# A change to a kernel

A Trainium2 kernel in raw Bass. Each change is traced through the code before it is run; then its result is given, and at the end why.

## The inputs

From the reference program:

~~~python
kernel_name = 'mk_seq_postln_d1_jaxref_r8_41ce86'
_drawn_inputs = setup_inputs
def setup_inputs(seed: int=0):
    np.random.seed(seed)
    _w = jnp.asarray
    def _L0_attn_setup():
        import jax, jax.numpy as jnp
        import numpy as np
        HEADS = 16
        DIM_HEAD = 64
        B, T, C = (4, 256, 128)
        def apply_rope(x):
            d = x.shape[-1]
            seq_len = x.shape[1]
            inv_freq = 1.0 / 10000.0 ** (jnp.arange(0, d, 2, dtype=jnp.float32) / d)
            pos = jnp.arange(seq_len, dtype=jnp.float32)
            ang = pos[:, None] * inv_freq[None, :]
            sin = jnp.sin(ang)[None]
            cos = jnp.cos(ang)[None]
            x1, x2 = (x[..., 0::2], x[..., 1::2])
            rot = jnp.stack([x1 * cos - x2 * sin, x1 * sin + x2 * cos], axis=-1)
            return rot.reshape(x.shape)
        key = jax.random.key(seed)
        ks = jax.random.split(key, 6)
        inner = HEADS * DIM_HEAD
        w = 0.02
        return {'x': jax.random.normal(ks[0], (B, T, C), dtype=jnp.float32), 'Wq': jax.random.normal(ks[1], (C, inner), dtype=jnp.float32) * w, 'Wk': jax.random.normal(ks[2], (C, inner), dtype=jnp.float32) * w, 'Wv': jax.random.normal(ks[3], (C, inner), dtype=jnp.float32) * w, 'Wo': jax.random.normal(ks[4], (inner, C), dtype=jnp.float32) * w, 'bo': jnp.zeros((C,), dtype=jnp.float32)}
    _L0_attn_in = _L0_attn_setup()
    def _L0_ffn_setup():
        import jax, jax.numpy as jnp
        import numpy as np
        B, S, H, E, K, I = (4, 256, 128, 8, 2, 512)
        GATE_EPS = 1e-06
        LN_EPS = 1e-05
        key = jax.random.key(seed)
        k0, k1, k2, k3 = jax.random.split(key, 4)
        x = jax.random.normal(k0, (B, S, H), jnp.float32)
        gate_w = jax.random.normal(k1, (E, H), jnp.float32) * np.float32(np.sqrt(2.0 / (H + E)))
        expert_bias = jnp.zeros((E,), jnp.float32)
        w_up = jax.random.normal(k2, (E, I, H), jnp.float32) * np.float32(np.sqrt(2.0 / (H + I)))
        w_down = jax.random.normal(k3, (E, H, I), jnp.float32) * np.float32(np.sqrt(2.0 / (H + I)))
        return {'x': x, 'gate_w': gate_w, 'expert_bias': expert_bias, 'w_up': w_up, 'w_down': w_down}
    _L0_ffn_in = _L0_ffn_setup()
    _d = {'L0_attn_x': _L0_attn_in['x'], 'L0_attn_Wq': _L0_attn_in['Wq'], 'L0_attn_Wk': _L0_attn_in['Wk'], 'L0_attn_Wv': _L0_attn_in['Wv'], 'L0_attn_Wo': _L0_attn_in['Wo'], 'L0_attn_bo': _L0_attn_in['bo'], 'L0_ffn_gate_w': _L0_ffn_in['gate_w'], 'L0_ffn_expert_bias': _L0_ffn_in['expert_bias'], 'L0_ffn_w_up': _L0_ffn_in['w_up'], 'L0_ffn_w_down': _L0_ffn_in['w_down']}
    _x0 = _d['L0_attn_x']
    _d['L0_attn_x'] = jax.random.normal(jax.random.fold_in(jax.random.key(seed), 1), (8, 512, 128), dtype=_x0.dtype)
    del _x0
    return _d
def setup_inputs(seed=0):
    import zlib
    import numpy as np
    out = dict(_drawn_inputs(seed))
    spreads = {'L0_attn_bo': (0.0, 0.1), 'L0_ffn_expert_bias': (0.0, 0.1)}
    factors = {'L0_attn_Wq': 8.0, 'L0_attn_Wk': 8.0}
    for name, (base, spread) in spreads.items():
        noise = np.random.default_rng([zlib.crc32(name.encode()), seed]).standard_normal(out[name].shape)
        drawn = base * np.exp(spread * noise) if base else spread * noise
        out[name] = jnp.asarray(drawn.astype(out[name].dtype))
    for name, factor in factors.items():
        out[name] = (out[name] * factor).astype(out[name].dtype)
    return out
~~~

## The kernel

This version passes the check below. Parts that the changes do not touch are left out, as marked.

~~~python
import concourse.bass as bass
from concourse import mybir
from contextlib import ExitStack
F32 = mybir.dt.float32
ALU = mybir.AluOpType
ACT = mybir.ActivationFunctionType
AX = mybir.AxisListType
P = 128
B, T, C = 8, 512, 128
D = 64
HEADS = 16
PAIRS = HEADS // 2
E, I = 8, 512
QB = T // P
NT = B * QB
IB = I // P
UNITS = B * PAIRS
BLK = 2 * QB
ORDER = [(0, 3), (0, 1), (1, 3), (0, 2), (1, 2), (1, 1), (0, 0), (1, 0)]
LAG = 4
K = 2
TILES = (B * T * K + E * (P - 1)) // P + 1
TILES += -TILES % 4
REGION = B * T + P
SPARE = E * REGION
Y0 = TILES * P
ROW = C + 2
XT = 4
QJ, KJ, AJ, VJ, YJ = 1, 3, 4, 5, 7
LN_EPS = 1e-5
VAR, X1, LOGITS_READ, SHIFTED, CHOSEN, RANKS_READ, SLOTS, ROUTE = 3, 5, 6, 8, 23, 26, 34, 34
POOL_SET = 15
MAGIC = 1.5 * 2.0 ** 23
I32 = mybir.dt.int32
GATE_EPS = 1e-6
NEG = -3.0e38
HUGE = 3.0e38
def build_block(nc, xT_h, x_h, wqkv_h, wo_h, bo_h, cos_h, sin_h, gate_h, ebias_h, wup_h, wdown_h, xrows, yrows, out_h):
    ctx = ExitStack()
    with ctx:
        def sb(name, shape, dtype=F32):
            return ctx.enter_context(nc.sbuf_tensor(name, shape, dtype))
        def ps(name):
            return ctx.enter_context(nc.psum_tensor(name, [P, 512], F32))
        def sem(name):
            return ctx.enter_context(nc.semaphore(name))
        ident = sb("ident", [P, P])
        causal = sb("causal", [P, T])
        cos_t = sb("cos_t", [P, T])
        sin_t = sb("sin_t", [P, T])
        bo_t = sb("bo_t", [P, C])
        gate_t = sb("gate_t", [P, E])
        ebias_t = sb("ebias_t", [P, E])
# ... lines 54 to 58 left out
        tile_no = sb("tile_no", [1, TILES])
        eps_t = sb("eps_t", [P, 1])
        warm = sb("warm", [P, 1])
        region = sb("region", [P, E])
        pad_rows = sb("pad_rows", [P, ROW])
        x_acc = sb("x_acc", [P, NT, C])
        f_acc = sb("f_acc", [P, NT, C])
        xs = [sb(f"xs{i}", [P, T]) for i in range(2)]
        wqkv = [sb(f"wqkv{i}", [P, 3 * P]) for i in range(2)]
        wo = [sb(f"wo{i}", [P, C]) for i in range(2)]
        qT = [sb(f"qT{i}", [P, T]) for i in range(2)]
        kM = [sb(f"kM{i}", [P, 2, T]) for i in range(2)]
        V = [sb(f"V{i}", [P, QB, P]) for i in range(2)]
        PT = [sb(f"PT{i}", [P, 2, QB, T]) for i in range(2)]
        OT = [sb(f"OT{i}", [P, T]) for i in range(2)]
        Sm = [sb(f"Sm{i}", [P, T]) for i in range(4)]
        Pr = [sb(f"Pr{i}", [P, T]) for i in range(BLK)]
        q_cos, q_rot, k_cos, k_rot = (sb(n, [P, T]) for n in ("q_cos", "q_rot", "k_cos", "k_rot"))
        nmax = sb("nmax", [P, BLK])
        rsum = sb("rsum", [P, BLK])
        rinv = sb("rinv", [P, BLK])
        st = sb("st", [P, QB, 6])
        mv = sb("mv", [P, QB, 2])
# ... lines 82 to 101 left out
        wup = sb("wup", [P, E * I])
        wdown = sb("wdown", [P, E * IB, C])
        xt = [sb(f"xt{i}", [P, ROW]) for i in range(XT)]
        xT = [sb(f"xT{i}", [P, P]) for i in range(2)]
        w_tile = [sb(f"w_tile{i}", [P, I]) for i in range(2)]
        hT = [sb(f"hT{i}", [P, I]) for i in range(2)]
        ys = [sb(f"ys{i}", [P, C]) for i in range(XT)]
        y_row = [sb(f"y_row{i}", [P, 1], I32) for i in range(XT)]
        y_weight = [sb(f"y_weight{i}", [P, 1]) for i in range(XT)]
        st2 = sb("st2", [P, 2, NT, 6])
        mv2 = sb("mv2", [P, 2, NT, 2])
        sd2 = sb("sd2", [P, 2, NT])
        rstd2 = sb("rstd2", [P, 2, NT])
        shift2 = sb("shift2", [P, 2, NT])
        SB = [ps(f"SB{i}") for i in range(4)]
        TB = [ps("TB0"), ps("TB1")]
        AB = ps("AB")
        OB = ps("OB")
        XB, HB, FB = [AB, SB[3]], SB[0:2], [OB, SB[2]]
        consts_in = sem("consts_in")
        x_in = sem("x_in")
        xw_in = [sem("xw_in0"), sem("xw_in1")]
        wo_in = [sem("wo_in0"), sem("wo_in1")]
        pool_set = sem("pool_set")
        q_proj, k_proj, v_proj = sem("q_proj"), sem("k_proj"), sem("v_proj")
        q_read, k_read = sem("q_read"), sem("k_read")
        q_mul, k_mul = sem("q_mul"), sem("k_mul")
        q_ready, k_ready, v_ready = sem("q_ready"), sem("k_ready"), sem("v_ready")
# ... lines 130 to 172 left out
        def x_tile(b, i):
            return x_acc[:, bass.ds(b * QB + i, 1), :].rearrange("p a c -> p (a c)")
        def y_buf(b):
            flat = PT[b // 4][:, :, :, :].rearrange("p h b q -> p (h b q)")
            n = QB * K * C
            return flat[:, (b % 4) * n:(b % 4 + 1) * n].rearrange("p (t c) -> p t c", t=QB)
        block = ctx.enter_context(nc.Block())
        def wait(eng, semaphore, count):
            if not isinstance(count, int) or count > 0:
                eng.wait_ge(semaphore, count)
        def attention_units(eng, emit, peeled=PAIRS):
            for n in range(2):
                emit(n, n, n, 0, n == 0, False)
            with eng.Fori(1, PAIRS // 2) as t:
                for n in range(2):
                    emit(2 * t + n, n, None, 0, False, False)
            with eng.Fori(1, B - 1) as b:
                for n in range(peeled):
                    emit(PAIRS * b + n, n % 2, n, b, False, False)
                if peeled < PAIRS:
                    with eng.Fori(peeled // 2, PAIRS // 2) as t:
                        for n in range(2):
                            emit(PAIRS * b + 2 * t + n, n, None, b, False, False)
            for n in range(PAIRS):
                emit(PAIRS * (B - 1) + n, n % 2, n, B - 1, False, n == PAIRS - 1)
        def tiles(eng, emit):
            for n in range(XT):
                emit(n, n, n == 0, False)
# ... lines 201 to 205 left out
        def norm_order(delay):
            order_ = [nb for k in range(B + 2) for nb in (((1, k - delay), (0, k)) if delay == 2 else ((0, k), (1, k - delay)))]
            return [(n, b) for n, b in order_ if 0 <= b < B]
        def gathered(n, b):
            return norm_order(1).index((n, b)) + 1
        def scaled(n, b):
            return norm_order(2).index((n, b)) + 1
        @block.sync
        def _(sp):
            def load_xw(u, p):
                wait(sp, v_proj, u - 1)
                batch, pair = u // PAIRS, u % PAIRS
                sp.dma_start(xs[p][:, :], xT_h[:, bass.ds(batch * T, T)]).then_inc(xw_in[p], 16)
                sp.dma_start(wqkv[p][:, :], wqkv_h[bass.ds(pair, 1), :, :].rearrange("a c n -> c (a n)")).then_inc(xw_in[p], 16)
            def attention_loads(u, p, n, batch, first, last):
                if first:
                    load_xw(0, 0)
                    for dst, src in ((cos_t, cos_h), (sin_t, sin_h), (bo_t, bo_h), (gate_t, gate_h), (ebias_t, ebias_h)):
                        sp.dma_start(dst[:, :], src).then_inc(consts_in, 16)
                if not last:
                    load_xw(u + 1, 1 - p)
                wait(sp, y_done, u - 1)
                sp.dma_start(wo[p][:, :], wo_h[bass.ds((u % PAIRS) * P, P), :]).then_inc(wo_in[p], 16)
                if first:
                    sp.dma_start(x_acc[:, :, :], x_h.rearrange("(t p) c -> p t c", p=P)).then_inc(x_in, 16)
                if isinstance(u, int) and u == 1:
                    sp.dma_start(wup[:, :], wup_h).then_inc(w_in, 16)
                    sp.dma_start(wdown[:, :, :], wdown_h).then_inc(w_in, 16)
                    sp.wait_ge(pad_set, 1)
                    sp.dma_start(xrows[SPARE:SPARE + P, :], pad_rows[:, :]).then_inc(spare_sent, 16)
            attention_units(sp, attention_loads, peeled=0)
            sp.wait_ge(pads_ready, 1)
            for e in range(E):
                row = sp.value_load(pad_at[0:1, e:e + 1], min_val=0, max_val=SPARE)
                sp.dma_start(xrows[bass.ds(row, P), :], pad_rows[:, :]).then_inc(pads_sent, 16)
            sp.wait_ge(rows_sent, 16 * B * QB * K)
            sp.wait_ge(pads_sent, 16 * E)
            sp.wait_ge(spare_sent, 16)
            sp.wait_ge(tables_ready, 1)
            def tile_loads(t, s, first, last):
                wait(sp, x_tr, t - XT + 1)
                wait(sp, meta_taken, t - XT + 1)
                row = sp.value_load(tile_row[0:1, bass.ds(t, 1)], min_val=0, max_val=SPARE)
                sp.dma_start(xt[s][:, :], xrows[bass.ds(row, P), :]).then_inc(xt_in[s], 16)
            tiles(sp, tile_loads)
            for s in range(XT):
                sp.wait_ge(ys_sent[s], 16 * (TILES // XT))
            y_v = yrows[Y0:Y0 + B * T * K, :].rearrange("(t p k) c -> p t (k c)", p=P, k=K)
            for b in range(B):
                sp.dma_start(y_buf(b), y_v[:, QB * b:QB * b + QB, :]).then_inc(y_in[b], 16)
            out_v = out_h.rearrange("(t p) c -> p t c", p=P)
            for b in range(B):
                sp.wait_ge(normed2, scaled(1, b))
                sp.wait_ge(last_normed, b + 1)
                sp.dma_start(out_v[:, QB * b:QB * b + QB, :], f_acc[:, QB * b:QB * b + QB, :]).then_inc(out_sent, 16)
            sp.wait_ge(out_sent, 16 * B)
        @block.gpsimd
        def _(pool):
            for p in range(2):
                nc.gpsimd.memset(kM[p][:, :, :], 0.0).then_inc(pool_set, 1)
            nc.gpsimd.memset(ident[:, :], 0.0).then_inc(pool_set, 1)
            nc.gpsimd.memset(causal[:, :], 0.0).then_inc(pool_set, 1)
            nc.gpsimd.iota(order[:, :], pattern=[[-1, E]], base=E, channel_multiplier=0,
                           allow_small_or_imprecise_dtypes=True).then_inc(pool_set, 1)
            nc.gpsimd.memset(pad_rows[:, :], 0.0).then_inc(pad_set, 1)
            nc.gpsimd.memset(before_t[:, :], 1.0).then_inc(pool_set, 1)
            nc.gpsimd.memset(ones_t[:, :], 1.0).then_inc(pool_set, 1)
            for dst, pattern, base, step in (
                    (row_id[:, :, :], [[K * P, NT], [1, K]], Y0, K), (pad_id[:, :], [[P, TILES]], 0, 1),
                    (tile_no[:, :], [[1, TILES]], 0, 0),
                    (next_row[:, :], [[REGION, E]], 0, 0), (region[:, :], [[REGION, E]], 0, 0)):
                nc.gpsimd.iota(dst, pattern=pattern, base=base, channel_multiplier=step,
                               allow_small_or_imprecise_dtypes=True).then_inc(pool_set, 1)
            pool.wait_ge(pool_set, 12)
            nc.gpsimd.affine_select(out=before_t[:, :], in_=before_t[:, :], compare_op=ALU.is_gt, fill=0.0,
                                    base=0, pattern=[[1, P]], channel_multiplier=-1).then_inc(pool_set, 1)
            nc.gpsimd.affine_select(out=ident[:, :], in_=ident[:, :], compare_op=ALU.not_equal, fill=1.0,
                                    base=0, pattern=[[-1, P]], channel_multiplier=1).then_inc(pool_set, 1)
            nc.gpsimd.affine_select(out=causal[:, T - P:T], in_=causal[:, T - P:T], compare_op=ALU.is_ge, fill=NEG,
                                    base=0, pattern=[[-1, P]], channel_multiplier=1).then_inc(pool_set, 1)
            pool.wait_ge(consts_in, 16 * 5)
            def rotate(u, p):
                pool.wait_ge(q_read, u + 1)
                nc.gpsimd.tensor_tensor(q_rot[:, :], q_rot[:, :], sin_t[:, :], ALU.mult).then_inc(q_mul, 1)
                wait(pool, scored, BLK * (u - 1))
                pool.wait_ge(q_mul, u + 1)
                nc.gpsimd.tensor_tensor(qT[p][:, :], q_cos[:, :], q_rot[:, :], ALU.add).then_inc(q_ready, 1)
                if isinstance(u, int) and u == 0:
                    return
                pool.wait_ge(k_read, u + 1)
                nc.gpsimd.tensor_tensor(k_rot[:, :], k_rot[:, :], sin_t[:, :], ALU.mult).then_inc(k_mul, 1)
                pool.wait_ge(k_mul, u + 1)
                for h in range(2):
                    half = slice(D * h, D * h + D)
                    nc.gpsimd.tensor_tensor(kM[p][half, h, :], k_cos[half, :], k_rot[half, :], ALU.add).then_inc(k_ready, 1)
            def send_rows(b, choices):
                for i, k in choices:
                    nc.gpsimd.indirect_dma_start(
                        out=xrows, out_offset=bass.IndirectOffsetOnAxis(ap=slot[:, i, k:k + 1], axis=0),
                        in_=pay[:, i, k, :], in_offset=None).then_inc(rows_sent, 16)
            def rows_ready(b):
                pool.wait_ge(routed, ROUTE * b + SLOTS)
                pool.wait_ge(pay_ready, b + 1)
            all_rows = [(i, k) for i in range(QB) for k in range(K)]
            sends = {6: all_rows[0:4], 7: all_rows[4:8]}
            def attention(u, p, n, batch, first, last):
                route = n is not None and not (isinstance(batch, int) and batch == 0)
                if route and n == 6:
                    rows_ready(batch - 1)
                if route and n in (0, 7):
                    sent = {0: 0, 7: 4}[n]
                    wait(pool, rows_sent, 16 * (QB * K * (batch - 1) + sent))
                rotate(u, p)
                if route and n in sends:
                    pool.wait_ge(k_ready, 2 * u + 2)
                    pool.sem_inc(rows_turn, 1)
                    send_rows(batch - 1, sends[n])
            attention_units(pool, attention)
            pool.wait_ge(k_ready, 2 * UNITS)
            rows_ready(B - 1)
            send_rows(B - 1, all_rows)
            def send_y(t, s, first, last):
                pool.wait_ge(y_ready, t + 1)
                pool.sem_inc(y_turn, 1)
                nc.gpsimd.indirect_dma_start(
# ... lines 331 to 333 left out
            def sum_choices(b):
                y = y_buf(b)
                pool.wait_ge(y_in[b], 16)
                nc.gpsimd.tensor_tensor(f_acc[:, QB * b:QB * b + QB, :], y[:, :, 0:C], y[:, :, C:K * C],
                                        ALU.add).then_inc(y_summed, 1)
            def norm_last(b):
                i = QB * b + QB - 1
                pool.wait_ge(factors_ready, scaled(1, b))
                nc.gpsimd.tensor_scalar(f_acc[:, i, :], f_acc[:, i, :], mv2[:, 1, i, 0:1], rstd2[:, 1, i:i + 1],
                                        ALU.subtract, ALU.mult).then_inc(last_normed, 1)
            sum_choices(0)
            for k in range(1, B + 2):
                if k < B:
                    sum_choices(k)
                if k >= 2:
                    norm_last(k - 2)
        @block.tensor
        def _(pe):
            def project_q(u, p):
                pe.wait_ge(xw_in[p], 32 * (u // 2 + 1))
                wait(pe, v_ready, u)
                nc.tensor.matmul(AB[:, :], wqkv[p][:, 0:P], xs[p][:, :], start=True, stop=True).then_inc(q_proj, 1)
            def project_k(u, p, bank=AB):
                if bank is AB:
                    pe.wait_ge(q_read, u + 1)
                nc.tensor.matmul(bank[:, :], wqkv[p][:, P:2 * P], xs[p][:, :], start=True, stop=True).then_inc(k_proj, 1)
            def project_v(u, p, bank=AB):
                if bank is AB:
                    pe.wait_ge(k_read, u + 1)
                for kb in range(QB):
                    last = nc.tensor.matmul(bank[:, kb * P:kb * P + P], xs[p][:, kb * P:kb * P + P],
                                            wqkv[p][:, 2 * P:3 * P], start=True, stop=True)
                last.then_inc(v_proj, 1)
            def score(u, p, j):
                g, (h, qb) = BLK * u + j, ORDER[j]
                wait(pe, maxed, g - 3)
                nc.tensor.matmul(SB[j % 4][:, 0:(qb + 1) * P], qT[p][:, qb * P:qb * P + P], kM[p][:, h, 0:(qb + 1) * P],
                                 start=True, stop=True).then_inc(scored, 1)
            def transpose(u, p, j):
                g, qb = BLK * u + j, ORDER[j][1]
                pe.wait_ge(normed, g + 1)
                wait(pe, pt_ready, g - 1)
                for kb in range(qb + 1):
                    last = nc.tensor.transpose(TB[j % 2][:, kb * P:kb * P + P], Pr[j][:, kb * P:kb * P + P], ident[:, :])
                last.then_inc(transposed, 1)
            def attend(u, p, blocks):
                if blocks[0] == 0:
                    pe.wait_ge(pt_ready, BLK * (u + 1))
                    pe.wait_ge(v_ready, u + 1)
                    wait(pe, y_added, u)
                for kb in blocks:
                    for h in range(2):
                        last = nc.tensor.matmul(OB[D * h:D * h + D, kb * P:T], V[p][:, kb, D * h:D * h + D],
                                                PT[p][:, h, kb, kb * P:T], start=(kb == 0), stop=(kb == QB - 1))
                if blocks[-1] == QB - 1:
                    last.then_inc(pv_done, 1)
            def project_out(u, p):
                pe.wait_ge(wo_in[p], 16 * (u // 2 + 1))
                pe.wait_ge(o_ready, u + 1)
                for i in range(QB):
                    last = nc.tensor.matmul(OB[:, i * P:i * P + P], OT[p][:, i * P:i * P + P], wo[p][:, :],
                                            start=True, stop=True)
                last.then_inc(y_done, 1)
            def transpose_x1(b, outputs):
                pe.wait_ge(routed, ROUTE * b + X1)
                pe.wait_ge(y_added, outputs)
                for i in range(QB):
                    last = nc.tensor.transpose(OB[:, i * P:i * P + P], pay[:, i, 0, 0:C], ident[:, :])
                last.then_inc(x1_tr, 1)
# ... lines 403 to 408 left out
            def rank(b, outputs):
                pe.wait_ge(routed, ROUTE * b + CHOSEN)
                pe.wait_ge(y_added, outputs)
                flat = cc[:, :, :].rearrange("p n e -> p (n e)")
                nc.tensor.matmul(OB[:, 0:QB * E], before_t[:, :], flat, start=True, stop=True)
                nc.tensor.matmul(OB[:, QB * E:2 * QB * E], ones_t[:, :], flat, start=True, stop=True).then_inc(ranked, 1)
            def attention(u, p, n, batch, first, last):
                route = n is not None and not (isinstance(batch, int) and batch == 0)
                if first:
                    project_q(0, 0)
                    project_k(0, 0, SB[2])
                    project_v(0, 0, SB[3])
                    pe.wait_ge(pool_set, POOL_SET)
                pe.wait_ge(q_ready, u + 1)
                pe.wait_ge(k_ready, 2 * u + 2)
                for j in range(BLK):
                    if first and j == 3:
                        pe.wait_ge(v_ready, 1)
                    score(u, p, j)
                    if j >= LAG:
                        transpose(u, p, j - LAG)
                    elif not first:
                        transpose(u - 1, 1 - p, BLK + j - LAG)
                    if j == QJ and not last:
                        project_q(u + 1, 1 - p)
                    if j == KJ and not last:
                        project_k(u + 1, 1 - p)
                    if route and (n, j) == (2, 1):
                        transpose_x1(batch - 1, u - 1)
                    if route and (n, j) == (2, 3):
                        logits(batch - 1)
                    if route and (n, j) == (4, 1):
                        rank(batch - 1, u - 1)
                    if j == AJ and not first:
                        if route and n == 2:
                            pe.wait_ge(routed, ROUTE * (batch - 1) + LOGITS_READ)
                        if route and n == 4:
                            pe.wait_ge(routed, ROUTE * (batch - 1) + RANKS_READ)
                        attend(u - 1, 1 - p, [0])
                    if j == AJ + 1 and not first:
                        attend(u - 1, 1 - p, [1, 2, 3])
                    if j == VJ and not last:
                        project_v(u + 1, 1 - p)
                    if j == YJ and not first:
                        project_out(u - 1, 1 - p)
            attention_units(pe, attention)
            u = UNITS - 1
            for j in range(BLK - LAG, BLK):
                transpose(u, 1, j)
# ... lines 458 to 463 left out
            def transpose_x(t, s):
                p = s % 2
                pe.wait_ge(xt_in[s], 16 * (t // XT + 1))
                nc.tensor.transpose(XB[p][:, 0:P], xt[s][:, 0:C], ident[:, :]).then_inc(x_tr, 1)
            def up(t, s):
                p = s % 2
# ... lines 470 to 475 left out
            def down(t, s, e):
                p = s % 2
                pe.wait_ge(gelu_done, t + 1)
                wait(pe, y_ready, t - 1)
                for ib in range(IB):
                    last = nc.tensor.matmul(FB[p][:, 0:C], hT[p][:, ib * P:ib * P + P],
# ... lines 482 to 484 left out
            def expert(t):
                return pe.value_load(tile_expert[0:1, bass.ds(t, 1)], min_val=0, max_val=E - 1)
# ... lines 487 to 503 left out
        def _(act):
            def copy_v(u, p, bank=AB):
                act.wait_ge(v_proj, u + 1)
                nc.scalar.activation(V[p][:, :, :], bank[:, :].rearrange("k (b f) -> k b f", b=QB), ACT.Copy).then_inc(v_ready, 1)
            def exp(u, p, j):
                g, qb = BLK * u + j, ORDER[j][1]
                act.wait_ge(maxed, g + 1)
                wait(act, transposed, g - BLK + 1)
                n = (qb + 1) * P
                nc.scalar.activation(Pr[j][:, 0:n], Sm[j % 4][:, 0:n], ACT.Exp, bias=nmax[:, j:j + 1], scale=-1.0,
                                     accum_out=rsum[:, j:j + 1]).then_inc(exped, 1)
            def copy_pt(u, p, j):
                h, qb = ORDER[j]
                act.wait_ge(transposed, BLK * u + j + 1)
                nc.scalar.activation(PT[p][:, h, 0:qb + 1, qb * P:qb * P + P],
                                     TB[j % 2][:, 0:(qb + 1) * P].rearrange("k (b q) -> k b q", q=P),
                                     ACT.Copy).then_inc(pt_ready, 1)
            def copy_o(u, p):
                act.wait_ge(pv_done, u + 1)
                nc.scalar.activation(OT[p][:, :], OB[:, :], ACT.Copy).then_inc(o_ready, 1)
            def root(b):
                act.wait_ge(eps_set, 1)
                act.wait_ge(routed, ROUTE * b + VAR)
                nc.scalar.activation(sd[:, :], mv[:, :, 1], ACT.Sqrt, bias=eps_t[:, 0:1]).then_inc(sd_ready, 1)
            def copy_x1T(b):
                act.wait_ge(x1_tr, b + 1)
                nc.scalar.activation(x1T[:, :], OB[:, :], ACT.Copy).then_inc(x1T_ready, 1)
            def copy_rows(b):
                act.wait_ge(routed, ROUTE * b + X1)
                nc.scalar.activation(pay[:, :, 1, 0:C], pay[:, :, 0, 0:C], ACT.Copy).then_inc(pay_ready, 1)
                nc.scalar.activation(x_acc[:, bass.ds(b * QB, QB), :], pay[:, :, 0, 0:C], ACT.Copy).then_inc(x1_kept, 1)
            def exp_logits(b):
                act.wait_ge(routed, ROUTE * b + SHIFTED)
                nc.scalar.activation(wt[:, :, :], lg[:, :, :], ACT.Exp).then_inc(gate_exp, 1)
            def attention(u, p, n, batch, first, last):
                route = n is not None and not (isinstance(batch, int) and batch == 0)
                if first:
                    copy_v(0, 0, SB[3])
                for j in range(BLK):
                    if j == AJ + 2 and not first:
                        copy_o(u - 1, 1 - p)
                    if j == VJ + 1 and not last:
                        copy_v(u + 1, 1 - p)
                    if route and (n, j) == (2, 2):
                        copy_x1T(batch - 1)
                    if j >= LAG:
                        copy_pt(u, p, j - LAG)
                    elif not first:
                        copy_pt(u - 1, 1 - p, BLK + j - LAG)
                    exp(u, p, j)
                    if route and (n, j) == (1, 4):
                        root(batch - 1)
                    if route and (n, j) == (2, 6):
                        exp_logits(batch - 1)
                    if route and (n, j) == (3, 0):
                        copy_rows(batch - 1)
            attention_units(act, attention)
# ... lines 561 to 570 left out
            def copy_xT(t, s):
                act.wait_ge(x_tr, t + 1)
                nc.scalar.activation(xT[s % 2][:, :], XB[s % 2][:, 0:P], ACT.Copy).then_inc(xT_ready, 1)
            def ffn(t, s, first, last):
                if first:
                    copy_xT(0, 0)
                if not last:
                    copy_xT(t + 1, s + 1)
                act.wait_ge(up_done, t + 1)
                nc.scalar.activation(hT[s % 2][:, :], HB[s % 2][:, :], ACT.Gelu).then_inc(gelu_done, 1)
            tiles(act, ffn)
            def root2_of(n, b):
                of = slice(QB * b, QB * b + QB)
                act.wait_ge(var2, gathered(n, b))
                nc.scalar.activation(sd2[:, n, of], mv2[:, n, of, 1], ACT.Sqrt, bias=eps_t[:, 0:1]).then_inc(root2, 1)
            def norm2_of(n, b):
                act.wait_ge(factors_ready, scaled(n, b))
                for i in range(QB * b, QB * b + QB - n):
                    last = nc.scalar.activation(f_acc[:, i, :], f_acc[:, i, :], ACT.Identity,
# ... lines 590 to 601 left out
        def _(dve):
            steps = [0]
            def done(ins):
                steps[0] += 1
                ins.then_inc(chain, 1)
                dve.wait_ge(chain, steps[0])
# ... lines 608 to 629 left out
            def mask_max(u, j):
                n = (ORDER[j][1] + 1) * P
                nc.vector.tensor_tensor_reduce(out=Sm[j % 4][:, 0:n], in0=SB[j % 4][:, 0:n], in1=causal[:, T - n:T],
                                               scale=-0.125, scalar=HUGE, op0=ALU.add, op1=ALU.min,
                                               accum_out=nmax[:, j:j + 1]).then_inc(maxed, 1)
            def invert(u, j):
                dve.wait_ge(exped, BLK * u + j + 1)
                nc.vector.reciprocal(rinv[:, j:j + 1], rsum[:, j:j + 1]).then_inc(inverted, 1)
            def norm(u, j):
                n = (ORDER[j][1] + 1) * P
                dve.wait_ge(inverted, BLK * u + j + 1)
                nc.vector.tensor_scalar(Pr[j][:, 0:n], Pr[j][:, 0:n], rinv[:, j:j + 1], None,
                                        ALU.mult).then_inc(normed, 1)
# ... lines 643 to 651 left out
            def over_e(t):
                return t[:, :].unsqueeze(2).to_broadcast([P, QB, E])
            def over_t(t):
                return t[:, :].unsqueeze(1).to_broadcast([P, QB, E])
            def stats(b, tiles_):
                for i in tiles_:
                    last = nc.vector.bn_stats(st[:, i, :], x_tile(b, i))
                return last
            def sum_stats(b):
                for i in range(QB):
                    last = nc.vector.bn_aggr(mv[:, i, :], st[:, i, :])
                return last
# ... lines 664 to 680 left out
            def row_weights(b):
                nc.vector.tensor_tensor(pay[:, :, 0, C], m1[:, :], den[:, :], ALU.mult)
                return nc.vector.tensor_tensor(pay[:, :, 1, C], m2[:, :], den[:, :], ALU.mult)
            def ahead(i):
                return lambda b: nc.vector.tensor_tensor(before_n[:, i, :], before_n[:, i - 1, :], ranks[:, QB + i - 1, :], ALU.add)
            def place_rows(b):
                nc.vector.tensor_tensor(next_row[:, :], before_n[:, QB - 1, :], ranks[:, 2 * QB - 1, :], ALU.add)
                return nc.vector.tensor_tensor(slots_f[:, :, :], before_n[:, :, :], ranks[:, 0:QB, :], ALU.add)
            def mask_slots(b):
                nc.vector.tensor_tensor(c1[:, :, :], c1[:, :, :], slots_f[:, :, :], ALU.mult)
                return nc.vector.tensor_tensor(c2[:, :, :], c2[:, :, :], slots_f[:, :, :], ALU.mult)
            def sum_slots(b):
                nc.vector.tensor_reduce(slot_f[:, :, 0], c1[:, :, :], AX.X, ALU.add)
                return nc.vector.tensor_reduce(slot_f[:, :, 1], c2[:, :, :], AX.X, ALU.add)
            def write_slots(b):
                nc.vector.tensor_copy(pay[:, :, :, C + 1], row_id[:, bass.ds(b * QB, QB), :])
                return nc.vector.tensor_copy(slot[:, :, :], slot_f[:, :, :])
# ... lines 698 to 730 left out
            def route_step(b, place):
                for i, (at, needs, step) in enumerate(route_steps):
                    if place is None or at == place:
                        wait(dve, routed, ROUTE * b + i)
                        for semaphore, count in needs(b) if needs else []:
                            wait(dve, semaphore, count)
                        if i < VAR:
                            dve.sem_inc(stats_turn, 1)
                        step(b).then_inc(routed, 1)
            def attention(u, p, n, batch, first, last):
                route = n is not None and not (isinstance(batch, int) and batch == 0)
                if first:
                    dve.wait_ge(consts_in, 16 * 5)
                    rope_q(0)
                    first_k()
                    nc.vector.memset(eps_t[:, :], LN_EPS).then_inc(eps_set, 1)
                    dve.wait_ge(pool_set, POOL_SET)
                for j in range(BLK):
                    if j == 0 and not (isinstance(u, int) and u < 2):
                        add_y(u - 2)
                    if j == QJ + 1 and not last:
                        rope_q(u + 1)
                    if j == KJ + 1 and not last:
                        rope_k(u + 1)
                    if route:
                        route_step(batch - 1, (n, j, 0))
                    before = (u, j - 2) if j >= 2 else None if first else (u - 1, BLK + j - 2)
                    dve.wait_ge(scored, BLK * u + j + 1)
                    if before:
                        invert(*before)
                    mask_max(u, j)
                    if before:
                        norm(*before)
                    if isinstance(u, int) and u == 1 and 0 < j <= QB:
                        dve.wait_ge(x_in, 16)
                        part = x_acc[:, (j - 1) * NT // QB:j * NT // QB, :]
                        nc.vector.tensor_tensor(part, part, bo_t[:, :].unsqueeze(1).to_broadcast([P, NT // QB, C]),
                                                ALU.add).then_inc(x_set, 1)
                    if route:
                        route_step(batch - 1, (n, j, 1))
# ... lines 771 to 790 left out
            def by_expert(t):
                return t[0:1, 0:E].unsqueeze(1).to_broadcast([1, TILES, E])
            def by_tile(t):
                return t[0:1, :].unsqueeze(2).to_broadcast([1, TILES, E])
# ... lines 795 to 808 left out
            def take_meta(t, s):
                wait(dve, ys_sent[s], 16 * (t // XT))
                dve.wait_ge(xt_in[s], 16 * (t // XT + 1))
                nc.vector.tensor_tensor(y_row[s][:, :], xt[s][:, C + 1:C + 2], pad_id[:, bass.ds(t, 1)], ALU.max)
                nc.vector.tensor_copy(y_weight[s][:, :], xt[s][:, C:C + 1]).then_inc(meta_taken, 1)
            def take_expert(t, s):
                e = dve.value_load(tile_expert[0:1, bass.ds(t, 1)], min_val=0, max_val=E - 1)
                wait(dve, up_done, t - 1)
                nc.vector.tensor_copy(w_tile[s % 2][:, :], wup[:, bass.ds(e * I, I)]).then_inc(w_ready, 1)
            def ffn(t, s, first, last):
                if first:
# ... lines 820 to 833 left out
            def gather_stats(n, b):
                for i in range(QB * b, QB * b + QB):
                    last = nc.vector.bn_stats(st2[:, n, i, :], f_acc[:, i, :])
                last.then_inc(stats_in, 1)
            def sum_stats2(n, b):
                dve.wait_ge(stats_in, gathered(n, b))
                for i in range(QB * b, QB * b + QB):
                    last = nc.vector.bn_aggr(mv2[:, n, i, :], st2[:, n, i, :])
                last.then_inc(var2, 1)
            def factors(n, b):
                of = slice(QB * b, QB * b + QB)
                dve.wait_ge(root2, gathered(n, b))
                done(nc.vector.reciprocal(rstd2[:, n, of], sd2[:, n, of]))
                nc.vector.scalar_tensor_tensor(out=shift2[:, n, of], in0=mv2[:, n, of, 0], scalar=-1.0,
                                               in1=rstd2[:, n, of], op0=ALU.mult, op1=ALU.mult).then_inc(factors_ready, 1)
            def twice_x1(b):
                part = f_acc[:, QB * b:QB * b + QB, :]
                dve.wait_ge(normed2, scaled(0, b))
                nc.vector.scalar_tensor_tensor(out=part, in0=x_acc[:, QB * b:QB * b + QB, :], scalar=2.0, in1=part,
                                               op0=ALU.mult, op1=ALU.add).then_inc(x1_twice, 1)
            dve.wait_ge(x1_kept, B)
            for k in range(B + 2):
                if k < B:
                    dve.wait_ge(y_summed, k + 1)
                    gather_stats(0, k)
                if k >= 2:
                    factors(1, k - 2)
                if k < B:
                    sum_stats2(0, k)
                if 1 <= k <= B:
                    twice_x1(k - 1)
                if k < B:
                    factors(0, k)
                if 1 <= k <= B:
                    dve.wait_ge(x1_twice, k)
# ... lines 869 to 871 left out
def rope_tables():
    import numpy as np
    inv_freq = (np.float32(1.0) / np.float32(10000.0) ** (np.arange(0, D, 2, dtype=np.float32) / np.float32(D))).astype(np.float32)
    ang = (np.arange(T, dtype=np.float32)[None, :] * inv_freq[:, None]).astype(np.float32)
    sign = np.array([-1.0, 1.0], np.float32)[:, None]
    cos = np.tile(np.repeat(np.cos(ang), 2, axis=0), (2, 1))
    sin = np.tile((np.sin(ang)[:, None, :] * sign).reshape(D, T), (2, 1))
    return np.ascontiguousarray(cos, np.float32), np.ascontiguousarray(sin, np.float32)
def kernel(**inputs):
    import numpy as np
    import concourse.bacc as bacc
    from concourse.bass_utils import run_bass_kernel_spmd
    a = {k.replace("L0_", ""): np.asarray(v) for k, v in inputs.items()}
    cos, sin = rope_tables()
    x = a["attn_x"].reshape(B * T, C)
    qkv = [a[f"attn_W{n}"].reshape(C, PAIRS, P).transpose(1, 0, 2) for n in "qkv"]
    arrays = {
        "xT": x.T,
        "x": x,
        "wqkv": np.concatenate(qkv, axis=2),
        "wo": a["attn_Wo"],
        "bo": np.broadcast_to(a["attn_bo"], (P, C)),
        "cos": cos,
        "sin": sin,
        "gate": a["ffn_gate_w"].T,
        "ebias": np.broadcast_to(a["ffn_expert_bias"], (P, E)),
# ... lines 898 to 902 left out
    args = [nc.dram_tensor(k, v.shape, mybir.dt.from_np(v.dtype), kind="ExternalInput").ap() for k, v in arrays.items()]
    args.append(nc.dram_tensor("xrows", (SPARE + P, ROW), F32, kind="Internal").ap())
    args.append(nc.dram_tensor("yrows", (Y0 + B * T * K, C), F32, kind="Internal").ap())
    out = nc.dram_tensor("out_0", (B * T, C), F32, kind="ExternalOutput").ap()
# ... lines 907 to 910 left out
~~~

## The check

Each version is built for the chip and then run in the instruction-level simulator with its race detector on. The run must end, and the outputs must be finite and agree with the reference within bounds. A version can fail by a data race, a semaphore race, a deadlock, NaN or inf, wrong values, a read of memory that it has not written, or a refusal by the build. The simulator fills memory that was never written with NaN and refuses most reads of bytes that still belong to an earlier tile.

## Change 1, to the kernel above

~~~diff
--- before.py
+++ after.py
@@ -2,6 +2,7 @@
 from concourse import mybir
 from contextlib import ExitStack
 F32 = mybir.dt.float32
+F32R = mybir.dt.float32r
 ALU = mybir.AluOpType
 ACT = mybir.ActivationFunctionType
 AX = mybir.AxisListType
@@ -35,7 +36,7 @@
 GATE_EPS = 1e-6
 NEG = -3.0e38
 HUGE = 3.0e38
-def build_block(nc, xT_h, x_h, wqkv_h, wo_h, bo_h, cos_h, sin_h, gate_h, ebias_h, wup_h, wdown_h, xrows, yrows, out_h):
+def build_block(nc, xT_h, x_h, wqk_h, wv_h, wo_h, bo_h, cos_h, sin_h, gate_h, ebias_h, wup_h, wdown_h, xrows, yrows, out_h):
     ctx = ExitStack()
     with ctx:
         def sb(name, shape, dtype=F32):
@@ -62,9 +63,11 @@
         region = sb("region", [P, E])
         pad_rows = sb("pad_rows", [P, ROW])
         x_acc = sb("x_acc", [P, NT, C])
-        f_acc = sb("f_acc", [P, NT, C])
-        xs = [sb(f"xs{i}", [P, T]) for i in range(2)]
-        wqkv = [sb(f"wqkv{i}", [P, 3 * P]) for i in range(2)]
+        x_next = sb("x_next", [P, T])
+        x_cur = sb("x_cur", [P, T])
+        x_hi, x_lo = sb("x_hi", [P, T], F32R), sb("x_lo", [P, T], F32R)
+        wqk = sb("wqk", [P, PAIRS // 2, 2, 4 * P], F32R)
+        wv = sb("wv", [P, PAIRS, P])
         wo = [sb(f"wo{i}", [P, C]) for i in range(2)]
         qT = [sb(f"qT{i}", [P, T]) for i in range(2)]
         kM = [sb(f"kM{i}", [P, 2, T]) for i in range(2)]
@@ -72,7 +75,8 @@
         PT = [sb(f"PT{i}", [P, 2, QB, T]) for i in range(2)]
         OT = [sb(f"OT{i}", [P, T]) for i in range(2)]
         Sm = [sb(f"Sm{i}", [P, T]) for i in range(4)]
-        Pr = [sb(f"Pr{i}", [P, T]) for i in range(BLK)]
+        Pr_all = sb("Pr_all", [P, BLK, T])
+        Pr = [Pr_all[:, i, :] for i in range(BLK)]
         q_cos, q_rot, k_cos, k_rot = (sb(n, [P, T]) for n in ("q_cos", "q_rot", "k_cos", "k_rot"))
         nmax = sb("nmax", [P, BLK])
         rsum = sb("rsum", [P, BLK])
@@ -105,9 +109,11 @@
         xT = [sb(f"xT{i}", [P, P]) for i in range(2)]
         w_tile = [sb(f"w_tile{i}", [P, I]) for i in range(2)]
         hT = [sb(f"hT{i}", [P, I]) for i in range(2)]
+        w_stage = [w_tile[0], w_tile[1], hT[0], hT[1]]
         ys = [sb(f"ys{i}", [P, C]) for i in range(XT)]
         y_row = [sb(f"y_row{i}", [P, 1], I32) for i in range(XT)]
         y_weight = [sb(f"y_weight{i}", [P, 1]) for i in range(XT)]
+        f_acc = Pr_all[:, :, :].rearrange("p b (n c) -> p (b n) c", c=C)
         st2 = sb("st2", [P, 2, NT, 6])
         mv2 = sb("mv2", [P, 2, NT, 2])
         sd2 = sb("sd2", [P, 2, NT])
@@ -120,7 +126,10 @@
         XB, HB, FB = [AB, SB[3]], SB[0:2], [OB, SB[2]]
         consts_in = sem("consts_in")
         x_in = sem("x_in")
-        xw_in = [sem("xw_in0"), sem("xw_in1")]
+        x0_in, wv_in, x_next_in = sem("x0_in"), sem("wv_in"), sem("x_next_in")
+        wqk_in = [sem(f"wqk_in{i}") for i in range(PAIRS // 2)]
+        w_high, w_split = sem("w_high"), sem("w_split")
+        x_high, x_split, x_moved = sem("x_high"), sem("x_split"), sem("x_moved")
         wo_in = [sem("wo_in0"), sem("wo_in1")]
         pool_set = sem("pool_set")
         q_proj, k_proj, v_proj = sem("q_proj"), sem("k_proj"), sem("v_proj")
@@ -180,12 +189,11 @@
         def wait(eng, semaphore, count):
             if not isinstance(count, int) or count > 0:
                 eng.wait_ge(semaphore, count)
+        def last_batch(batch):
+            return isinstance(batch, int) and batch == B - 1
         def attention_units(eng, emit, peeled=PAIRS):
-            for n in range(2):
-                emit(n, n, n, 0, n == 0, False)
-            with eng.Fori(1, PAIRS // 2) as t:
-                for n in range(2):
-                    emit(2 * t + n, n, None, 0, False, False)
+            for n in range(PAIRS):
+                emit(n, n % 2, n, 0, n == 0, False)
             with eng.Fori(1, B - 1) as b:
                 for n in range(peeled):
                     emit(PAIRS * b + n, n % 2, n, b, False, False)
@@ -212,18 +220,19 @@
             return norm_order(2).index((n, b)) + 1
         @block.sync
         def _(sp):
-            def load_xw(u, p):
-                wait(sp, v_proj, u - 1)
-                batch, pair = u // PAIRS, u % PAIRS
-                sp.dma_start(xs[p][:, :], xT_h[:, bass.ds(batch * T, T)]).then_inc(xw_in[p], 16)
-                sp.dma_start(wqkv[p][:, :], wqkv_h[bass.ds(pair, 1), :, :].rearrange("a c n -> c (a n)")).then_inc(xw_in[p], 16)
             def attention_loads(u, p, n, batch, first, last):
                 if first:
-                    load_xw(0, 0)
-                    for dst, src in ((cos_t, cos_h), (sin_t, sin_h), (bo_t, bo_h), (gate_t, gate_h), (ebias_t, ebias_h)):
-                        sp.dma_start(dst[:, :], src).then_inc(consts_in, 16)
-                if not last:
-                    load_xw(u + 1, 1 - p)
+                    sp.dma_start(x_cur[:, :], xT_h[:, 0:T]).then_inc(x0_in, 16)
+                    for i in range(PAIRS // 2):
+                        sp.dma_start(w_stage[i][:, :], wqk_h[:, i * 4 * P:(i + 1) * 4 * P]).then_inc(wqk_in[i], 16)
+                        if i == 0:
+                            for dst, src in ((cos_t, cos_h), (sin_t, sin_h), (bo_t, bo_h), (gate_t, gate_h), (ebias_t, ebias_h)):
+                                sp.dma_start(dst[:, :], src).then_inc(consts_in, 16)
+                            sp.dma_start(wv[:, :, :], wv_h.rearrange("c (p n) -> c p n", p=PAIRS)).then_inc(wv_in, 16)
+                if n == 0 and not last_batch(batch):
+                    wait(sp, x_moved, batch)
+                    wait(sp, x_split, batch)
+                    sp.dma_start(x_next[:, :], xT_h[:, bass.ds(batch * T + T, T)]).then_inc(x_next_in, 16)
                 wait(sp, y_done, u - 1)
                 sp.dma_start(wo[p][:, :], wo_h[bass.ds((u % PAIRS) * P, P), :]).then_inc(wo_in[p], 16)
                 if first:
@@ -233,7 +242,7 @@
                     sp.dma_start(wdown[:, :, :], wdown_h).then_inc(w_in, 16)
                     sp.wait_ge(pad_set, 1)
                     sp.dma_start(xrows[SPARE:SPARE + P, :], pad_rows[:, :]).then_inc(spare_sent, 16)
-            attention_units(sp, attention_loads, peeled=0)
+            attention_units(sp, attention_loads, peeled=2)
             sp.wait_ge(pads_ready, 1)
             for e in range(E):
                 row = sp.value_load(pad_at[0:1, e:e + 1], min_val=0, max_val=SPARE)
@@ -298,6 +307,11 @@
                 for h in range(2):
                     half = slice(D * h, D * h + D)
                     nc.gpsimd.tensor_tensor(kM[p][half, h, :], k_cos[half, :], k_rot[half, :], ALU.add).then_inc(k_ready, 1)
+            def split_weights(i):
+                pool.wait_ge(wqk_in[i], 16)
+                nc.gpsimd.tensor_copy(wqk[:, i, 0, :], w_stage[i][:, :]).then_inc(w_high, 1)
+                pool.wait_ge(w_high, i + 1)
+                nc.gpsimd.tensor_tensor(wqk[:, i, 1, :], w_stage[i][:, :], wqk[:, i, 0, :], ALU.subtract).then_inc(w_split, 1)
             def send_rows(b, choices):
                 for i, k in choices:
                     nc.gpsimd.indirect_dma_start(
@@ -316,6 +330,8 @@
                     sent = {0: 0, 7: 4}[n]
                     wait(pool, rows_sent, 16 * (QB * K * (batch - 1) + sent))
                 rotate(u, p)
+                if isinstance(u, int) and 2 <= u < 2 + PAIRS // 2:
+                    split_weights(u - 2)
                 if route and n in sends:
                     pool.wait_ge(k_ready, 2 * u + 2)
                     pool.sem_inc(rows_turn, 1)
@@ -349,20 +365,37 @@
                     norm_last(k - 2)
         @block.tensor
         def _(pe):
-            def project_q(u, p):
-                pe.wait_ge(xw_in[p], 32 * (u // 2 + 1))
+            def project(bank, n, which, batch):
+                at = (n % 2) * 2 * P + which * P
+                if isinstance(batch, int) and batch == 0:
+                    return nc.tensor.matmul(bank[:, :], w_stage[n // 2][:, at:at + P], x_cur[:, :], start=True, stop=True)
+                high, low = (wqk[:, n // 2, i, at:at + P] for i in range(2))
+                nc.tensor.matmul(bank[:, :], high, x_hi[:, :], start=True, stop=False)
+                nc.tensor.matmul(bank[:, :], low, x_hi[:, :], start=False, stop=False)
+                return nc.tensor.matmul(bank[:, :], high, x_lo[:, :], start=False, stop=True)
+            def project_q(u, n, batch):
+                if isinstance(batch, int) and batch == 0:
+                    pe.wait_ge(wqk_in[n // 2], 16)
+                    pe.wait_ge(x0_in, 16)
+                elif n == 0:
+                    pe.wait_ge(w_split, PAIRS // 2)
+                    pe.wait_ge(x_split, batch)
                 wait(pe, v_ready, u)
-                nc.tensor.matmul(AB[:, :], wqkv[p][:, 0:P], xs[p][:, :], start=True, stop=True).then_inc(q_proj, 1)
-            def project_k(u, p, bank=AB):
+                project(AB, n, 0, batch).then_inc(q_proj, 1)
+            def project_k(u, n, batch, bank=AB):
                 if bank is AB:
                     pe.wait_ge(q_read, u + 1)
-                nc.tensor.matmul(bank[:, :], wqkv[p][:, P:2 * P], xs[p][:, :], start=True, stop=True).then_inc(k_proj, 1)
-            def project_v(u, p, bank=AB):
+                project(bank, n, 1, batch).then_inc(k_proj, 1)
+            def project_v(u, n, batch, bank=AB):
+                if isinstance(u, int) and u == 0:
+                    pe.wait_ge(wv_in, 16)
                 if bank is AB:
                     pe.wait_ge(k_read, u + 1)
+                if n == 0:
+                    wait(pe, x_moved, batch)
                 for kb in range(QB):
-                    last = nc.tensor.matmul(bank[:, kb * P:kb * P + P], xs[p][:, kb * P:kb * P + P],
-                                            wqkv[p][:, 2 * P:3 * P], start=True, stop=True)
+                    last = nc.tensor.matmul(bank[:, kb * P:kb * P + P], x_cur[:, kb * P:kb * P + P],
+                                            wv[:, n, :], start=True, stop=True)
                 last.then_inc(v_proj, 1)
             def score(u, p, j):
                 g, (h, qb) = BLK * u + j, ORDER[j]
@@ -415,10 +448,11 @@
             def attention(u, p, n, batch, first, last):
                 route = n is not None and not (isinstance(batch, int) and batch == 0)
                 if first:
-                    project_q(0, 0)
-                    project_k(0, 0, SB[2])
-                    project_v(0, 0, SB[3])
+                    project_q(0, 0, 0)
+                    project_k(0, 0, 0, SB[2])
+                    project_v(0, 0, 0, SB[3])
                     pe.wait_ge(pool_set, POOL_SET)
+                following = ((n + 1) % PAIRS, batch + 1 if n == PAIRS - 1 else batch)
                 pe.wait_ge(q_ready, u + 1)
                 pe.wait_ge(k_ready, 2 * u + 2)
                 for j in range(BLK):
@@ -430,9 +464,9 @@
                     elif not first:
                         transpose(u - 1, 1 - p, BLK + j - LAG)
                     if j == QJ and not last:
-                        project_q(u + 1, 1 - p)
+                        project_q(u + 1, *following)
                     if j == KJ and not last:
-                        project_k(u + 1, 1 - p)
+                        project_k(u + 1, *following)
                     if route and (n, j) == (2, 1):
                         transpose_x1(batch - 1, u - 1)
                     if route and (n, j) == (2, 3):
@@ -448,7 +482,7 @@
                     if j == AJ + 1 and not first:
                         attend(u - 1, 1 - p, [1, 2, 3])
                     if j == VJ and not last:
-                        project_v(u + 1, 1 - p)
+                        project_v(u + 1, *following)
                     if j == YJ and not first:
                         project_out(u - 1, 1 - p)
             attention_units(pe, attention)
@@ -551,6 +585,14 @@
                     elif not first:
                         copy_pt(u - 1, 1 - p, BLK + j - LAG)
                     exp(u, p, j)
+                    if n == PAIRS - 2 and not last_batch(batch):
+                        if j == KJ + 2:
+                            act.wait_ge(x_next_in, 16 * (batch + 1))
+                            act.wait_ge(k_proj, u + 2)
+                            nc.scalar.activation(x_hi[:, :], x_next[:, :], ACT.Copy).then_inc(x_high, 1)
+                        if j == VJ + 2:
+                            act.wait_ge(v_proj, u + 2)
+                            nc.scalar.activation(x_cur[:, :], x_next[:, :], ACT.Copy).then_inc(x_moved, 1)
                     if route and (n, j) == (1, 4):
                         root(batch - 1)
                     if route and (n, j) == (2, 6):
@@ -761,6 +803,9 @@
                     mask_max(u, j)
                     if before:
                         norm(*before)
+                    if n == PAIRS - 2 and not last_batch(batch) and j == KJ + 3:
+                        dve.wait_ge(x_high, batch + 1)
+                        nc.vector.tensor_tensor(x_lo[:, :], x_next[:, :], x_hi[:, :], ALU.subtract).then_inc(x_split, 1)
                     if isinstance(u, int) and u == 1 and 0 < j <= QB:
                         dve.wait_ge(x_in, 16)
                         part = x_acc[:, (j - 1) * NT // QB:j * NT // QB, :]
@@ -856,10 +901,10 @@
                 if k < B:
                     dve.wait_ge(y_summed, k + 1)
                     gather_stats(0, k)
+                if k < B:
+                    sum_stats2(0, k)
                 if k >= 2:
                     factors(1, k - 2)
-                if k < B:
-                    sum_stats2(0, k)
                 if 1 <= k <= B:
                     twice_x1(k - 1)
                 if k < B:
@@ -884,11 +929,12 @@
     a = {k.replace("L0_", ""): np.asarray(v) for k, v in inputs.items()}
     cos, sin = rope_tables()
     x = a["attn_x"].reshape(B * T, C)
-    qkv = [a[f"attn_W{n}"].reshape(C, PAIRS, P).transpose(1, 0, 2) for n in "qkv"]
+    wqk = np.stack([a[f"attn_W{n}"].reshape(C, PAIRS, P) for n in "qk"], axis=2)
     arrays = {
         "xT": x.T,
         "x": x,
-        "wqkv": np.concatenate(qkv, axis=2),
+        "wqk": wqk.reshape(C, PAIRS * 2 * P),
+        "wv": a["attn_Wv"],
         "wo": a["attn_Wo"],
         "bo": np.broadcast_to(a["attn_bo"], (P, C)),
         "cos": cos,
~~~

### Trace

1. Hunks in order.
- `F32R` is added. `wqkv_h` becomes `wqk_h` and `wv_h`.
- `f_acc`, `xs` and `wqkv` are dropped. New: `x_next`, `x_cur`, `wv` in F32; `x_hi`, `x_lo`, `wqk` in F32R.
- `Pr` becomes slices of `Pr_all`, `w_stage` aliases `w_tile` and `hT`, and `f_acc` aliases `Pr_all`.
- `xw_in` goes; twelve semaphores are added.
- Batch 0 is fully unrolled in `attention_units`.
- SP: `load_xw` goes with its `v_proj` wait. One-time loads and one `x_next` load per batch are added, with `peeled=2`.
- Pool: `split_weights` at u = 2..5.
- PE: `project` does one F32 matmul in batch 0 and three F32R matmuls later. V reads `x_cur` and `wv`.
- ACT writes `x_hi` and `x_cur` at n = 6. DVE writes `x_lo`.
- Tail: `sum_stats2(0, k)` moves ahead of `factors(1, k - 2)`.
- Host: `wqk` is stacked and `wv` is passed directly.

2. Space. Freed per partition: 16 + 4 + 3 = 23 KiB. Added: four 2 KiB x buffers, `wqk` 4·2·512·4 B = 16 KiB, and `wv` 4 KiB, 28 KiB in all. The net growth is 5 KiB. The printed tensors now sum to about 185 KiB, against the roughly 208 KiB usable that the Trainium skill's "SBUF — State Buffer" gives. Some allocations are left out, so the total cannot be formed; the printed part is not near the limit.

3. Indices. The host `wqk` is [C, 8, 2, 128], flattened to 2048 columns. Stage i takes columns 512i..512i+511, which hold pairs 2i and 2i+1. `at = (n % 2) * 2 * P + which * P` gives 0 for Q of pair 0 and 384 for K of pair 7 in stage 3. Both match the layout. `wv[:, n, :]` holds columns 128n onward of Wv. The order of `arrays` (xT, x, wqk, wv, wo) agrees with the new signature. `following` is (0, 1) at u = 7 and (0, b+1) in the loop; at u = 63 it goes unused because `last` is set.

4. First reads in batch 0. `project_q` waits `wqk_in[n // 2]` ≥ 16 and `x0_in` ≥ 16, each fed by a single DMA. `project_k` follows it on PE with the same stage. `project_v` waits `wv_in` at u = 0, and later units stand behind that wait. `consts_in` still receives five DMAs, 80 in all, as Pool and DVE expect.

5. Is `wqk` written before it is read? Pool at u = 2, 3, 4, 5 waits `wqk_in[i]`, copies the high part, waits `w_high` ≥ i+1, and then subtracts. That wait closes the Pool-to-Pool read. The first reader is `project_q(8, 0, 1)`, issued in unit 7 at j = 1 behind `pe.wait_ge(w_split, PAIRS // 2)`, which is 4. Pool's splits need only DMAs and its own rotations up to u = 5, so no cycle forms.

6. Can `x_next` be overwritten while it is read? SP loads it at n = 0 of batches 0..6 after `x_moved` ≥ batch and `x_split` ≥ batch. Batch 0 skips both waits. Batch 3 needs the third increments, made at u = 22. Batch 7 loads nothing. `x_split` follows the `x_high` copy through DVE's wait, so all three readers are covered. ACT waits `x_next_in` ≥ 16, 32, … 112. The next DMA issues only after `x_moved`, which lies behind that wait, so one DMA at a time feeds the semaphore. With `peeled=2` SP sees n = 0 in every batch; its inner loop has `n` None and skips the load.

7. Is `x_hi` overwritten under a matmul? ACT writes it at n = 6, j = 5, after `k_proj` ≥ u+2. At u = 14 that is 16, the K projection of unit 15, issued by PE in unit 14 at j = 3. It is the last reader of the batch. The Trainium skill's "PSUM — Partial Sum Buffer" states that matmuls start and complete in program order, so the increment on the third matmul covers the earlier ones and the Q group. DVE's previous read of `x_hi` is ordered through `x_split`, the SP load and `x_next_in`. DVE writes `x_lo` behind `x_high` ≥ batch+1, which carries the `k_proj` order along. PE reads both only after `x_split` ≥ batch.

8. `x_cur`. ACT overwrites it at j = 7 after `v_proj` ≥ u+2: 8 at u = 6 and 56 at u = 54. That is the V projection of the batch's last unit. In batch 0 the Q and K matmuls of unit 7 also read `x_cur`; they precede V on PE and are covered by the same completion order. The new contents are read behind `wait(pe, x_moved, batch)`. This chain replaces the `v_proj` wait that left with `load_xw`.

9. Deadlock? ACT's wait at j = 5 needs PE at j = 3 of the same unit, which depends on nothing that ACT does later. DVE's wait at j = 6 needs ACT past `exp(u, p, 5)`, which needs DVE's `mask_max(u, 5)`, already issued. ACT's `v_proj` count at j = 7 was already met in `copy_v` at j = 6. PE asks for `x_split` and `x_moved` one unit after they are raised. Every new wait points backwards.

10. Aliases. `w_tile` and `hT` are rewritten in the FFN. Pool's reads end at `w_split` = 4, which PE waits on in unit 7. DVE (`scored`) and ACT (`up_done`) wait on later PE work before writing. `f_acc` is 8·512 = 32·128 columns, the size of `Pr_all`. Its first writer is `sum_choices`, behind `y_in[b]`, which SP issues after all `ys_sent`. Those follow `y_ready` and the FFN on PE, which comes after the last `Pr` transposes. The links in `down` and `weight_y` are left out. Each `f_acc` slice is fully written by the sum before `gather_stats` reads it behind `y_summed`.

11. PSUM and values. The three matmuls use `start=True`, False, False on the same 512 columns of `AB`, back to back, with nothing else opening that bank. The waits on `v_ready`, `q_read` and `k_read` remain. The sum is high·hi + low·hi + high·lo and drops only the low·lo term, which is second order in the rounding error.

12. Tail order. `sum_stats2(0, k)` waits only on `stats_in` from the `gather_stats` just before it. `factors` does not raise `var2`, so its order is unchanged, and `factors_ready` keeps (1, k−2) before (0, k). `var2` merely rises earlier. The end of this loop is left out.

13. Legality. Both operands of each split matmul are F32R and are written by engines, not by DMA, so no casting DMA lands on SP. Pool touches SBUF only. The two-input ops start at partition 0 on both inputs. On whether Pool, DVE and ACT may write or mix float32r, the Trainium skill does not say; this point stays open. `rope_q`, `rope_k`, `add_y` and `first_k` are partly left out.

14. Weighing. No race, cycle or unwritten read follows from the printed lines. The riskiest new access is ACT's overwrite of `x_cur`, closed by `act.wait_ge(v_proj, u + 2)` and `wait(pe, x_moved, batch)`. The remaining risk is a build refusal of the float32r writes or of space, possible but not shown. The forecast is a pass.

Verdict before the run: it passes the check (chance of passing: 72 in 100).

### Result

The version failed with a data race.

~~~text
RaceCondition: Serialization hazard (Pool instruction with Q7 core 0 reading SBUF partitions 64-79 then Pool instruction with Q7 core 4 reading SBUF partitions 64-79): the earlier instruction is Pool instruction #33 and engine Pool is only synchronized with Pool instructions through #31 when the current instruction issues; two Q7 cores both reading, or both writing, the same 16 SBUF partitions at the same time can corrupt data and hang the Pool engine (seen on trn2 hardware). Make the Pool engine wait for the earlier instruction's completion before it issues the current one.
Earlier instruction:
I-579 :  PL TensorTensor out=[dt.float32@kM0_set+66048:[[1024, 64], [1, 512]]] in=[dt.float32@k_cos_set+32768:[[512, 64], [1, 512]], dt.float32@k_rot_set+32768:[[512, 64], [1, 512]]] op=AluOpType.add  update:S[k_ready]++1
Current instruction:
I-581 :  PL TensorCopy wait:S[wqk_in0]>=16 out=[dt.float32r@wqk_set:[[4096, 128], [1, 512]]] in=[dt.float32@w_tile0_set:[[512, 128], [1, 512]]]  update:S[w_high]++1
~~~

## Trying a fix

The message pairs Pool instruction #33, the `kM` add with `half` = 64..127, with the `TensorCopy` to `wqk` that `split_weights(0)` issues after `rotate(2, 0)`. Cores are counted from the start partition, so in the add core 0 reads partitions 64-79. The copy starts at partition 0, so there core 4 reads them. Pool knows only of completion through #31, the `k_rot` multiply covered by its `k_mul` wait. `wqk_in[i]` says only that a DMA landed, and `w_high` comes after the copy. The call `split_weights(u - 2)` set this off, at u = 2 and equally at 3, 4 and 5. A repair can make Pool wait for the second `kM` add before each copy. Its own increment brings `k_ready` to 2u + 2, the count already awaited before `send_rows`; one wait at the call covers all four splits.

~~~diff
--- before.py
+++ after.py
@@ -332,4 +332,5 @@
                 rotate(u, p)
                 if isinstance(u, int) and 2 <= u < 2 + PAIRS // 2:
+                    pool.wait_ge(k_ready, 2 * u + 2)
                     split_weights(u - 2)
                 if route and n in sends:
~~~

At u = 2..5 the counts are 6, 8, 10 and 12, all raised by Pool adds already issued, so the wait closes the fault and adds no cycle. After the subtract, the next `rotate` starts at partition 0 with the same core mapping, and its `k_mul` wait precedes the next add from partition 64. No memory is added. What remains is a fault hidden later: float32r values, the `f_acc` alias or the tail order. The printed chains look closed, so a pass is likely. Chance of passing: 85 in 100.

The patched version passed the check.

The run confirms the cure in the simulator; the patched version was not run on a chip. The wait gives up the overlap of each copy with the two `kM` adds before it. "all raised by Pool adds already issued" is false: `rotate` returns at u = 0 before its `k_ready` adds, so the first two counts come from elsewhere, likely `first_k`, which is left out.

## Why change 1 failed

The deciding rule is in the message, and the Trainium skill's "GPSIMD Engine Reference" agrees that consecutive Pool instructions are no barrier between cores. Before the change, `send_rows` stood behind `pool.wait_ge(k_ready, 2 * u + 2)`, and the next `rotate` waited on `q_read`, which likely follows PE's own `k_ready` wait through `project_q` (`rope_q` is left out).

The trace in hindsight. Step 5 stopped short; what it says of `w_high` is true: "That wait closes the Pool-to-Pool read." It checked Pool-to-Pool ordering only inside `split_weights` and never looked at the instruction before the copy. It did not ask whether Pool instructions on different tensors need ordering.

The printed code showed the gap. `rotate` ends with an add on partitions 64 to 127, and the 128-partition copy follows it with only a DMA wait between. Two lines below the call, `send_rows` is guarded by a `k_ready` wait, although it touches neither `kM` nor `k_rot`.

Step 14's "No race, cycle or unwritten read follows from the printed lines" is therefore false. So are its naming of `x_cur` as the riskiest new access and its "The remaining risk is a build refusal". The counts in steps 6, 7 and 8 hold. The float32r and space doubts were not faults: the patched version keeps both and builds.

To carry over. When inserting a Pool instruction, check it against every Pool instruction, before or after it, that no wait yet orders against it. If the start partitions of their operands put different cores on the same 16 partitions, and both read or both write there, Pool must know the earlier one complete, by a wait (directly or through a chain of waits) or an explicit drain, even when the tensors differ. A wait on a DMA that does not itself follow the earlier instruction does not order them.
